# A change to a kernel

A Trainium2 kernel in raw Bass for eight cores. Each change is traced through the code before it is run; then its result is given, and at the end why.

## The inputs

The reference program's inputs, by name, type and shape, before any split over the cores:

~~~text
x: float32 [32, 100, 512]
ctx_4096: float32 [32, 1444, 512]
L0_attn_attn_qkvw: float32 [512, 1536]
L0_attn_attn_qkvb: float32 [1536]
L0_attn_attn_ow: float32 [512, 512]
L0_attn_attn_ob: float32 [512]
L0_xattn_wq: float32 [512, 512]
L0_xattn_wk: float32 [128, 512]
L0_xattn_wv: float32 [128, 512]
L0_xattn_wo: float32 [512, 512]
L0_xattn_ln_w: float32 [512]
L0_ffn_gate_wq: int32 [1792, 512]
L0_ffn_gate_scale: float32 [1792]
L0_ffn_up_wq: int32 [1792, 512]
L0_ffn_up_scale: float32 [1792]
L0_ffn_down_wq: int32 [512, 1792]
L0_ffn_down_scale: float32 [512]
~~~

## The kernel

This version passes the check below. Parts that the changes do not touch are left out, as marked.

~~~python
from contextlib import ExitStack
import concourse.bass as bass
from concourse import mybir
F32 = mybir.dt.float32
F32R = mybir.dt.float32r
I32 = mybir.dt.int32
ALU = mybir.AluOpType
ACT = mybir.ActivationFunctionType
AX = mybir.AxisListType
CORES, ALL_BATCHES = 8, 32
BATCH, SEQ, HID = ALL_BATCHES // CORES, 100, 512
TOK = BATCH * SEQ
CTX = 1444
HEADS, HD = 32, 16
KV = 8
REP = HEADS // KV
FFN = 1792
EARLY = 12
P = 128
CH = HID // P
EPS = 1e-5
SCALE = 0.25
VW = HD + 1
UN = [484, 480, 480]
UNITS = len(UN)
U0 = [sum(UN[:u]) for u in range(UNITS)]
UT = 4
KTN = [UN[k // UT] // UT for k in range(UNITS * UT)]
KT = len(KTN)
K0 = [sum(KTN[:k]) for k in range(KT)]
KTW, UW = max(KTN), max(UN)
TERMS = 3
STACK = TERMS * HD
PAIRS = 2
HALVES = KV // (2 * PAIRS)
GROUPS = 2 * PAIRS
PARTS = BATCH * HALVES
COLS = 2 * REP * SEQ
FULL, REST = divmod(COLS, P)
PER_PAIR = FULL * UNITS + 1
MAXIMA = PAIRS * PER_PAIR
UR = CTX // UNITS + 1
R0 = [0, UR, CTX - UR]
REST_COLS = (2 * UNITS - 1) * REST
MROW_DMAS = 2 * (PAIRS + 1)
KST_DMAS = 2 * TERMS
QST_DMAS = 2 * TERMS + TERMS
def triple(nc, out, lhs, rhs):
    last = None
    for n, ((ah, al), (bh, bl)) in enumerate(zip(lhs, rhs)):
        nc.tensor.matmul(out, ah, bh, start=n == 0, stop=False)
        nc.tensor.matmul(out, ah, bl, start=False, stop=False)
        last = nc.tensor.matmul(out, al, bh, start=False, stop=n == len(lhs) - 1)
    return last
def load_key_stacks(queue, keys, kparts, part, loaded):
    for group in range(2):
        for r, kind in enumerate((0, 0, 1)):
            at = STACK * group + HD * r
            src = kparts[kind].rearrange("(h a g d) k -> h g d a k", h=HALVES, a=PAIRS, g=2)
            queue.dma_start(keys[at:at + HD].bitcast(F32), src[part, group]).then_inc(loaded, 16)
def load_query_stacks(queue, queries, rest_queries, qparts, b, loaded):
    for group in range(2):
        for r, kind in enumerate((0, 1, 0)):
# ... lines 64 to 76 left out
def maximum(n):
    h, rest = divmod(n, MAXIMA)
    pair, rest = divmod(rest, PER_PAIR)
# ... lines 80 to 86 left out
        at = (UNITS - 1 - unit) * REST
# ... lines 88 to 95 left out
class Ring:
# ... lines 97 to 99 left out
    def bank(self, name):
        return self.uses[name] % self.banks
    def before(self, name):
# ... lines 103 to 108 left out
def encode_schedule():
    steps = [("inputs", 0), ("weights", 0, 0), ("inputs", 1), ("weights", 0, 1), ("weights", 1)]
    taken = 0
    reduced = 0
    queried = 0
    unread = []
    def maxima(count):
        nonlocal reduced
        end = min(reduced + count, MAXIMA)
        steps.extend([("max", n) for n in range(reduced, end)])
        if reduced < end == MAXIMA:
            steps.append(("turn_maxima", 0))
        reduced = end
    def read():
# ... lines 123 to 143 left out
    def early_queries():
# ... lines 145 to 167 left out
    for b in range(BATCH):
# ... lines 169 to 188 left out
        if b > 0:
            steps += [("normed_turned", b - 1)]
# ... lines 191 to 197 stand in the diff
    chunks(1)
    maxima(TAIL[1])
    steps += [("project", b)]
# ... lines 201 to 204 left out
    maxima(TAIL[3])
    steps += [("rms", b)]
    chunks(CHUNKS)
# ... lines 208 to 221 stand in the diff
    QUAD = (0, 2, 1, 3)
    CX = SPLIT_AHEAD + 1
    CF = 5
    with ExitStack() as ctx:
        def sb(name, shape, dt):
# ... lines 227 to 234 stand in the diff
        lnw_b = sb("lnw_b", [SEQ, HID], F32)
        ident = sb("ident", [P, P], F32)
# ... lines 237 to 252 stand in the diff
        otok = sb("otok", [SEQ, HID], F32)
        hn = otok
        oT_h = sb("oT_h", [P, CH, SEQ], F32R)
        oT_l = sb("oT_l", [P, CH, SEQ], F32R)
        q0_h, q0_l = oT_h, oT_l
        pmax = sb("pmax", [P, PAIRS, FULL, UNITS], F32)
# ... lines 259 to 268 stand in the diff
        rstd = sb("rstd", [SEQ, 1], F32)
        x1 = sb("x1", [SEQ, 2, HID], F32)
# ... lines 271 to 280 left out
        ps_x = ctx.enter_context(nc.psum_tensor("e_ps_x", [P, 2, 512], F32))
# ... lines 282 to 313 left out
        x_read = [sem(f"x_read{i}") for i in range(2)]
# ... lines 315 to 322 left out
        ssq_done = sem("ssq_done")
        me_done = sem("me_done")
# ... lines 325 to 332 stand in the diff
        qst0_ready = sem("qst0_ready")
        kst0_in = sem("kst0_in")
        qst0_in = sem("qst0_in")
        nmax_done = sem("nmax_done")
        mhi_done = sem("mhi_done")
# ... lines 338 to 344 stand in the diff
        CTX_HALF = 4
        def half_of(piece, h):
# ... lines 347 to 359 left out
        def wait_full(engine, step):
            engine.wait_ge(x_full[ring.bank(step)], ring.count(step))
        def wait_read(engine, step):
            engine.wait_ge(x_read[ring.bank(step)], ring.count(step))
# ... lines 364 to 367 left out
        def _(sp):
# ... lines 369 to 400 left out
            for step, *at in schedule:
# ... lines 402 to 425 left out
                elif step == "early_queries" and at[0] == CH - 1:
                    for m in range(CH):
                        wait_read(sp, ("early_queries", m))
                    for part, q in enumerate((q0_h, q0_l)):
                        sp.dma_start(qparts[part, 0].rearrange("c p t -> p c t"), q[:, :, :].bitcast(F32)).then_inc(q0_sent, 16)
                elif step == "load_queries":
                    sp.wait_ge(q0_sent, 2 * 16)
                    sp.wait_ge(qst0_ready, 2)
                    load_query_stacks(nc.sync, qst0, qrest0, qparts, 0, qst0_in)
                elif step == "turn_maxima":
# ... lines 436 to 452 stand in the diff
                i = ring.bank(step)
                if ring.before(step) > 0:
                    pe.wait_ge(x_read[i], ring.before(step))
# ... lines 456 to 460 left out
            def features(step, slot, tokens=slice(0, TOK)):
                out, full = use(step)
                some_features(out[:, tokens], step[1], slot, tokens).then_inc(full, 1)
# ... lines 464 to 471 left out
            def scores(b, n):
# ... lines 473 to 485 left out
            def turn(step):
# ... lines 487 to 502 left out
            def tokens(step):
# ... lines 504 to 537 left out
            for s in schedule:
# ... lines 539 to 557 left out
                elif step == "tokens_turned":
                    wait_read(pe, ("tokens", at[0], 1))
                    turn_rows(s, otok)
                elif step == "project":
                    wait_read(pe, ("tokens_turned", at[0]))
                    hidden(s, [(oT_h[:, c, :], oT_l[:, c, :]) for c in range(CH)], 1)
# ... lines 564 to 573 stand in the diff
                elif step == "max":
                    if at[0] == 0:
                        pe.wait_ge(kst0_in, 16 * KST_DMAS)
                        pe.wait_ge(qst0_in, 16 * QST_DMAS)
                    _, pair, tile, unit = maximum(at[0])
                    out, full = use(s)
                    scores_to_reduce(nc, out, qst0[:, pair, :], qrest0[:, pair, :], kst0[:, pair, :], tile, unit).then_inc(full, 1)
# ... lines 581 to 593 left out
        def _(act):
# ... lines 595 to 602 left out
            def turn(step):
# ... lines 604 to 608 left out
            for s in schedule:
# ... lines 610 to 658 left out
                elif step == "tokens_turned":
                    wait_full(act, s)
                    if at[0] > 0:
                        wait_full(act, ("project", at[0] - 1))
                    if at[0] == 2:
                        act.wait_ge(q0_sent, 2 * 16)
                    nc.scalar.copy(oT_h[:, :, :], tokens4(ps_x[:, ring.bank(s), :])).then_inc(oT_high, 1)
                elif step == "norm":
                    act.wait_ge(x1_done, at[0] + 1)
                    if at[0] > 0:
                        wait_full(act, ("normed_turned", at[0] - 1))
                    nc.scalar.activation(hn[:, :], x1[:, at[0] % 2, :], ACT.Square, scale=HID ** -0.5,
                                         accum_out=ssq[:, :]).then_inc(ssq_done, 1)
# ... lines 672 to 680 stand in the diff
                    nc.scalar.mul(q0_h[:, at[0], :], ps_x[:, ring.bank(s), 0:SEQ], SCALE).then_inc(q0_high, 1)
        @block.vector
        def _(dve):
            def weights(piece, *half):
                slot = piece % 2
                for h in half or range(2):
                    n = half_of(piece, h)
                    dve.wait_ge(w_high, n + 1)
                    nc.vector.tensor_tensor(w_l[:, slot, 2 * h:2 * h + 2, :], stage[:, n % 2, :].rearrange("p (c n) -> p c n", c=2),
                                            w_h[:, slot, 2 * h:2 * h + 2, :].bitcast(F32), ALU.subtract).then_inc(w_split, 1)
# ... lines 691 to 703 left out
            def turn(step):
# ... lines 705 to 709 left out
            def tokens(step):
# ... lines 711 to 721 left out
            for s in schedule:
# ... lines 723 to 777 left out
                elif step == "norm":
                    b = at[0]
                    dve.wait_ge(rstd_done, b + 1)
                    nc.vector.tensor_scalar(x1[:, b % 2, :], x1[:, b % 2, :], mv[:, 0:1], rstd[:, :], ALU.subtract, ALU.mult).then_inc(x1_done, 1)
                elif step == "rms":
                    b = at[0]
                    dve.wait_ge(rrms_done, b + 1)
                    if b > 0:
                        wait_full(dve, ("normed_turned", b - 1))
                    nc.vector.scalar_tensor_tensor(hn[:, :], x1[:, b % 2, :], rrms[:, :], lnw_b[:, :], ALU.mult, ALU.mult).then_inc(hn_done, 1)
                elif step == "normed_turned":
# ... lines 789 to 800 stand in the diff
                    nc.vector.scalar_tensor_tensor(q0_l[:, m, :], ps_x[:, ring.bank(s), 0:SEQ], SCALE, q0_h[:, m, :].bitcast(F32),
                                                   ALU.mult, ALU.subtract).then_inc(x_read[ring.bank(s)], 1)
                elif step == "max":
                    n = at[0]
                    _, pair, tile, unit = maximum(n)
                    scores = ps_x[:, ring.bank(s), :]
                    wait_full(dve, s)
                    if tile < FULL:
                        nc.vector.reduce_max(pmax[:, pair, tile, unit:unit + 1], scores[:, 0:UN[unit]], AX.X).then_inc(x_read[ring.bank(s)], 1)
# ... lines 810 to 829 left out
        def _(pool):
# ... lines 831 to 837 left out
            for step, *at in schedule:
# ... lines 839 to 853 left out
                elif step == "ctx_read":
# ... lines 855 to 859 left out
                    nc.gpsimd.tensor_tensor(kp_l[:, u % 2, 0:w], kp_l[:, u % 2, 0:w], kp_h[:, u % 2, 0:w].bitcast(F32),
                                            ALU.subtract).then_inc(kp_low, 1)
                elif step == "early_keys":
                    pool.wait_ge(w_split, 2 * len(pieces) + 1)
                    nc.gpsimd.memset(kst0[:, :, :].bitcast(F32), 1.0).then_inc(kst0_ready, 1)
                    pool.wait_ge(in_split, 2)
                    wait_read(pool, ("queries", CH - 1))
# ... lines 867 to 872 stand in the diff
                    pool.wait_ge(xb_in[b % 2], 16 * (b // 2 + 1))
                    nc.gpsimd.tensor_tensor(xb[:, b % 2, :], xb[:, b % 2, :], bout_b[:, :], ALU.add).then_inc(xb_done, 1)
                elif step == "project":
# ... lines 876 to 880 left out
                elif step == "norm":
                    b = at[0]
                    pool.wait_ge(ssq_done, b + 1)
# ... lines 884 to 890 stand in the diff
        def sem(name):
            return ctx.enter_context(nc.semaphore("c_" + name))
        HH = GROUPS * REP
# ... lines 894 to 900 stand in the diff
                                                          (("gate", gate_in), ("up", up_in), ("down", down_in))]
        STAGES = 3
        LOW_AT, FLAG_AT = 7 * KT + 4, 7 * KT + 9
        def square_at(i):
            return 8 + (i - CH) * 19 // 10
        def to_keep(i):
            kind, at, _ = PIECES[i]
            return kind == "wo" or kind != "down" and at < EARLY
        def kept(i):
# ... lines 910 to 916 stand in the diff
        pmax = sb("pmax", [P, 2, PAIRS, FULL, UNITS], F32)
        prest = sb("prest", [UNITS * REST, 2, PAIRS], F32)
        nmax = sb("nmax", [P, PAIRS * FULL], F32)
        nrest = sb("nrest", [PAIRS, REST], F32)
        mrow_h = sb("mrow_h", [PAIRS * FULL, P], F32R)
        mrow_l = sb("mrow_l", [PAIRS * FULL, P], F32R)
        mrest_h = sb("mrest_h", [PAIRS, REST], F32R)
        mrest_l = sb("mrest_l", [PAIRS, REST], F32R)
# ... lines 925 to 931 left out
        x1 = sb("x1", [SEQ, HID], F32)
# ... lines 933 to 938 left out
        stage = sb("stage", [P, STAGES, HID], I32)
        squares = sb("squares", [P, HID], F32)
        size = sb("size", [P, TILES * 3], F32)
        size_col = sb("size_col", [P, 1], F32)
# ... lines 943 to 948 stand in the diff
        ps_pv = ctx.enter_context(nc.psum_tensor("c_ps_pv", [P, 512], F32))
# ... lines 950 to 957 stand in the diff
        nmax_done = sem("nmax_done")
# ... lines 959 to 963 left out
        mrow_in = sem("mrow_in")
# ... lines 965 to 973 left out
        x1_in_sb = sem("x1_in")
# ... lines 975 to 988 left out
        size_most_done = sem("size_most_done")
# ... lines 990 to 996 stand in the diff
        def maxima_of(s):
            return next((h for h in range(1, PARTS) if taken_by(s - 2) < MAXIMA * (h + 1) <= taken_by(s - 1)), None)
        def step_work(s):
            h, k = divmod(s, KT)
            now = [("max", n) for n in taken(s)]
            parts = [now[0:1], now[1:2], now[2:3], now[3:]]
            if maxima_of(s):
                parts[1] = parts[1] + [("turn", maxima_of(s))]
            if k == 1 and h > 0:
                parts[2] = [("out", h - 1)] + parts[2]
            if h % HALVES == 0 and h > 0 and k in AFTER:
                parts[2] = [(AFTER[k], h // HALVES - 1)] + parts[2]
            if s in (LOW_AT, FLAG_AT):
                parts[2] = parts[2] + [("low" if s == LOW_AT else "flag", 0)]
            return parts
# ... lines 1012 to 1018 stand in the diff
        def load_piece(queue, i):
            kind, at, src = PIECES[i]
            if kind == "wo":
                queue.dma_start(stage[:, i % STAGES, :].bitcast(F32), wo[:, at, :]).then_inc(piece_in[i % STAGES], 16)
            else:
                queue.dma_start(stage[:, i % STAGES, :], src[at]).then_inc(piece_in[i % STAGES], 16)
        block = ctx.enter_context(nc.Block())
        @block.sync
        def _(sp):
            def load_keys(h):
                b, part = divmod(h, HALVES)
                if h >= SLOTS:
                    for i in range(PAIRS):
# ... lines 1032 to 1037 stand in the diff
                    for i in range(PAIRS):
                        sp.wait_ge(st_full[i], KT * HALVES * (b - QB + 1))
                load_query_stacks(nc.sync, qst[b % QB], qrest[b % QB], qparts, b, qst_in[b % QB])
            def load_maxima(h):
                b, part = divmod(h, HALVES)
                sp.wait_ge(mx_read, place["turn", h] + 1)
                sp.wait_ge(mrest_done, h)
                load_maxima_rows(nc.sync, qst[b % QB], part, (mrow_h, mrest_h), (mrow_l, mrest_l), mrow_in)
            def load_x1(b):
                if b > 0:
                    sp.wait_ge(mx_read, place["proj", b - 1] + 1)
                sp.dma_start(x1[:, :], x1_in[b]).then_inc(x1_in_sb, 16)
            def load_pieces(pieces):
                for i in pieces:
# ... lines 1052 to 1060 stand in the diff
            for h in range(PARTS):
                if h > 0 and h + SLOTS - 1 < PARTS:
                    load_keys(h + SLOTS - 1)
# ... lines 1064 to 1076 left out
        def _(pe):
            def to_bank(use):
                i = place[use]
                if i >= MX:
                    pe.wait_ge(mx_read, i - MX + 1)
                return i % MX
            def take_maximum(n):
                h, pair, tile, unit = maximum(n)
                b, part = divmod(h, HALVES)
                if n % MAXIMA == 0:
                    if b > 0:
                        pe.wait_ge(qst_in[b % QB], 16 * QST_DMAS * loads(b, QB))
                    pe.wait_ge(kst_in[h % SLOTS], 16 * KST_DMAS * loads(h, SLOTS))
                bank = to_bank(("max", n))
                if n % MAXIMA == 0 and h < SLOTS:
                    pe.wait_ge(k_ones[h], 1)
                rows = slice(0, P if b < QB else 2 * STACK)
# ... lines 1094 to 1099 stand in the diff
                nc.tensor.transpose(ps_mx[0:PAIRS * FULL, bank, 0:P], nmax[:, :], ident[:, :])
                nc.tensor.transpose(ps_mx[0:PAIRS, bank, P:P + UNITS * REST], prest[:, h % 2, :],
# ... lines 1102 to 1109 stand in the diff
                    done = nc.tensor.matmul(ps_st[0:KTN[k], pair, group, 0:REP * SEQ], kst[h % SLOTS][:, pair, K0[k]:K0[k] + KTN[k]],
                                            qst[h // HALVES % QB][:, h % HALVES * PAIRS + pair, group * REP * SEQ:(group + 1) * REP * SEQ],
                                            start=True, stop=True)
                done.then_inc(st_full[pair], 1)
            def values(s):
                h, k = divmod(s, KT)
                b, part = divmod(h, HALVES)
# ... lines 1117 to 1124 left out
            def turn_outputs(h):
# ... lines 1126 to 1135 left out
            def turn_tokens(b):
                pe.wait_ge(mx_read, place["out", HALVES * b + HALVES - 1] + 1)
                turn_rows(("o_turned", b), otok[:, :, :].rearrange("p a n -> p (a n)"), oT_full)
            def project(b):
                pe.wait_ge(mx_read, place["o_turned", b] + 1)
# ... lines 1141 to 1145 left out
            def turn_normed(b):
                pe.wait_ge(x2_done, b + 1)
# ... lines 1148 to 1157 stand in the diff
                    scores(s, 0)
                for kind, at in parts[0] + parts[1]:
                    fill[kind](at)
# ... lines 1161 to 1200 left out
        def _(dve):
            def take_maximum(n):
                h, pair, tile, unit = maximum(n)
# ... lines 1204 to 1207 left out
                if tile < FULL:
                    out, scores = pmax[:, h % 2, pair, tile, unit:unit + 1], ps_mx[:, bank, 0:UN[unit]]
                else:
                    out, scores = prest[:, h % 2, pair:pair + 1], ps_mx[0:UNITS * REST, bank, 0:UR]
                nc.vector.reduce_max(out, scores, AX.X).then_inc(mx_read, 1)
                if n % MAXIMA == MAXIMA - 1:
                    dve.wait_ge(mx_read, place["max", n] + 1)
                    if h > 1:
# ... lines 1216 to 1221 stand in the diff
                rest = ps_mx[0:PAIRS, bank, P:P + UNITS * REST].rearrange("p (u c) -> p c u", u=UNITS)
                dve.wait_ge(m_full, h)
                if h > 1:
                    dve.wait_ge(mrow_in, 16 * MROW_DMAS * (h - 1))
                nc.vector.tensor_copy(mrow_h[:, :], turned).then_inc(mhi_done, 1)
# ... lines 1227 to 1229 left out
                nc.vector.tensor_tensor(mrow_l[:, :], turned, mrow_h[:, :].bitcast(F32), ALU.subtract).then_inc(mx_read, 1)
# ... lines 1231 to 1233 left out
            def outputs(h):
# ... lines 1235 to 1240 left out
                b, part = divmod(h, HALVES)
# ... lines 1242 to 1246 left out
            def split_turned(step, full, high_done, high, low):
# ... lines 1248 to 1252 left out
                nc.vector.tensor_tensor(low, turned, high.bitcast(F32), ALU.subtract).then_inc(mx_read, 1)
            def split_tokens(b):
                if b > 0:
                    dve.wait_ge(proj_full, b)
# ... lines 1257 to 1262 stand in the diff
                dve.wait_ge(x1_in_sb, 16 * (b + 1))
                nc.vector.tensor_tensor(x2[:, b, :], ps_mx[0:SEQ, place["proj", b] % MX, :], x1[:, :], ALU.add).then_inc(mx_read, 1)
                dve.wait_ge(mx_read, place["proj", b] + 1)
                nc.vector.bn_stats(stats[:, :], x2[:, b, :]).then_inc(stats_done, 1)
# ... lines 1267 to 1270 left out
            def norm(b):
                dve.wait_ge(rstd_done, b + 1)
                nc.vector.tensor_scalar(x2[:, b, :], x2[:, b, :], mv[:, 0:1], rstd[:, :], ALU.subtract, ALU.mult).then_inc(x2_done, 1)
# ... lines 1274 to 1276 left out
            def low_parts_flag(_):
                dve.wait_ge(size_in, 16)
# ... lines 1279 to 1287 stand in the diff
        def _(pool):
            identity(nc, pool, ident[:, :], zeroed).then_inc(const_done, 1)
# ... lines 1290 to 1292 left out
            for slot in range(2, SLOTS):
                nc.gpsimd.memset(kst[slot][2 * STACK:P].bitcast(F32), 1.0).then_inc(k_ones[slot], 1)
                pool.wait_ge(k_ones[slot], 1)
            for b in range(1, QB):
                nc.gpsimd.memset(qrest[b][:, :, :].bitcast(F32), 0.0).then_inc(q_zeroed[b], 1)
                nc.gpsimd.memset(qst[b][:, :, :].bitcast(F32), 0.0).then_inc(q_zeroed[b], 1)
            def keep(i):
# ... lines 1300 to 1305 stand in the diff
                piece = stage[:, i % STAGES, :].bitcast(F32)
                nc.gpsimd.tensor_copy(wo_h[:, at, :], piece).then_inc(wo_high, 1)
                pool.wait_ge(wo_high, at + 1)
                nc.gpsimd.tensor_tensor(wo_l[:, at, :], piece, wo_h[:, at, :].bitcast(F32), ALU.subtract).then_inc(piece_kept, 1)
# ... lines 1310 to 1321 left out
                if to_keep(i):
                    keep(i)
# ... lines 1324 to 1330 stand in the diff
        def sem(name):
            return ctx.enter_context(nc.semaphore("f_" + name))
        TILES = FFN // P
        PIECES = 3
        STAGES = 4
        WEIGHTS = []
        for tile in range(TILES):
            WEIGHTS.append(("down", tile))
            late = EARLY + tile // 2
            if late < TILES:
# ... lines 1341 to 1347 stand in the diff
        gs = sb("gs", [P, TILES], F32)
        us = sb("us", [P, TILES], F32)
        ds = sb("ds", [SEQ, HID], F32)
# ... lines 1351 to 1390 left out
                return late_h[:, ("gate", "up").index(kind), tile - EARLY, :]
            return (gate_h if kind == "gate" else up_h)[:, tile, :]
# ... lines 1393 to 1396 left out
            return range(ready["down", tile] - 1, ready.get(("down", tile + 1), len(WEIGHTS) + 1) - 1)
# ... lines 1398 to 1431 left out
        def _(pe):
            def tiles(low):
# ... lines 1434 to 1438 left out
                def features(out, tile, piece):
                    w_high, w_low = weights(tile, piece)
                    for c in range(CH):
                        cols = slice(c * P, (c + 1) * P)
                        nc.tensor.matmul(out, w_high[:, cols], x2T_h[:, c, :], start=c == 0, stop=False)
                        done = nc.tensor.matmul(out, w_high[:, cols], x2T_l[:, c, :], start=False, stop=not low and c == CH - 1)
                        if low:
                            done = nc.tensor.matmul(out, w_low[:, cols], x2T_h[:, c, :], start=False, stop=c == CH - 1)
                    return done
# ... lines 1448 to 1452 left out
                def outputs(tile):
                    w_high, w_low = weights(tile, 2)
                    pe.wait_ge(hid_split, tile + 1)
                    for b in range(BATCH):
                        tokens = slice(b * SEQ, (b + 1) * SEQ)
                        first, last = tile == 0, tile == TILES - 1
# ... lines 1459 to 1549 left out
def program(nc, x, xT, ctxT, wqkv, bqk, bv, wout, bout, wqT, lnw, wkvT, head_mask, wo, gate, gscale, up, uscale, down, dscale, y):
    def scratch(name, shape, dt):
        return nc.dram_tensor(name, shape, dt, kind="Internal").ap()
    x1 = scratch("x1_scratch", (BATCH, SEQ, HID), F32)
    qparts = scratch("qparts_scratch", (2, BATCH, CH, P, SEQ), F32)
    kparts = scratch("kparts_scratch", (BATCH, 2, P, CTX), F32)
    low = scratch("low_scratch", (P, 1), F32)
    with ExitStack() as ctx:
        def sb(name, shape, dt):
            return ctx.enter_context(nc.sbuf_tensor(name, shape, dt))
        vaug = sb("vaug", [KTW, BATCH, KT, KV, VW], F32)
        with ExitStack() as before:
# ... lines 1562 to 1567 stand in the diff
            xT_f = early("e_xT_f", [P, CH, TOK])
            bv_b = early("e_bv_b", [SEQ, HID])
            bqk_b = early("e_bqk_b", [P, 2 * CH])
            mask = early("e_mask", [P, 2])
# ... lines 1572 to 1586 stand in the diff
    from concourse.bass_utils import run_bass_kernel_spmd
    a = {name: np.asarray(value) for name, value in inputs.items()}
# ... lines 1589 to 1591 left out
    x, ctx = a["x"], a["ctx_4096"]
# ... lines 1593 to 1608 left out
        "gate": a["L0_ffn_gate_wq"].reshape(tiles, P, CH, P).transpose(0, 3, 2, 1).reshape(tiles, P, HID),
        "gscale": a["L0_ffn_gate_scale"].reshape(tiles, P).T,
        "up": a["L0_ffn_up_wq"].reshape(tiles, P, CH, P).transpose(0, 3, 2, 1).reshape(tiles, P, HID),
        "uscale": a["L0_ffn_up_scale"].reshape(tiles, P).T,
        "down": a["L0_ffn_down_wq"].T.reshape(tiles, P, HID),
# ... lines 1614 to 1617 left out
    for name, value in {**per_core, **shared}.items():
        for core in range(CORES):
            maps[core][name] = np.ascontiguousarray(value[core] if name in per_core else value)
        args.append(nc.dram_tensor(name, maps[0][name].shape, mybir.dt.from_np(value.dtype), kind="ExternalInput").ap())
    args.append(nc.dram_tensor("y", (BATCH, SEQ, HID), F32, kind="ExternalOutput").ap())
# ... lines 1623 to 1625 left out
~~~

## The check

Each version is built for the chip and then run in the instruction-level simulator with its race detector on. The run must end, and the outputs must be finite and agree with the reference within bounds. A version can fail by a data race, a semaphore race, a deadlock, NaN or inf, wrong values, a read of memory that it has not written, or a refusal by the build. The simulator fills memory that was never written with NaN and refuses most reads of bytes that still belong to an earlier tile.

## Change 1, to the kernel above

~~~diff
--- before.py
+++ after.py
@@ -191,7 +191,7 @@
         if b == 1:
             steps.append(("early_keys",))
     b = BATCH - 1
-    steps += [("tokens", b, 0), ("tokens", b, 1)]
+    steps += [("tokens", b, 0), ("tokens", b, 1), ("second_keys",)]
     chunks(1)
     maxima(TAIL[0])
     steps += [("tokens_turned", b)]
@@ -208,14 +208,13 @@
     read()
     maxima(TAIL[4])
     steps += [("ctx_turned", BATCH * UNITS - 1), ("normed_turned", b)]
-    for m in range(CH):
-        steps.append(("query_parts", m))
-        maxima(-(-(MAXIMA - reduced) // (CH - m)))
+    assert reduced == MAXIMA
     return steps
-def encode(nc, x, xT, ctxT, wqkv, bqk, bv, wout, bout, wqT, lnw, wkvT, head_mask, stage, xT_f, bv_b, bqk_b, mask, vaug, kst0, qst0, qrest0, x1_out, qparts, kparts):
+def encode(nc, x, xT, ctxT, wqkv, bqk, bv, wout, bout, wqT, lnw, wkvT, head_mask, stage, xT_f, bv_b, bqk_b, mask, prob, xT_h, xT_l, w_h, w_l, xb,
+           vaug, kst0, kst1, qst0, qrest0, mrow_h, mrow_l, mrest_h, mrest_l, kst1_in, kst1_ones, mrow_in, x1_out, qparts, kparts):
     schedule = encode_schedule()
     ring = Ring([s for s in schedule if s[0] in ("keys", "queries", "values", "turn", "tokens", "tokens_turned", "project",
-                                                "normed_turned", "query_parts", "ctx_turned", "early_queries", "max", "turn_maxima")], 2)
+                                                "normed_turned", "ctx_turned", "early_queries", "max", "turn_maxima")], 2)
     CTX_UNITS = BATCH * UNITS
     HALF_HEADS = HEADS // 2
     QUADS = HALF_HEADS // 4
@@ -227,8 +226,6 @@
             return ctx.enter_context(nc.sbuf_tensor("e_" + name, shape, dt))
         def sem(name):
             return ctx.enter_context(nc.semaphore("e_" + name))
-        w_h = sb("w_h", [P, 2, CH, HID], F32R)
-        w_l = sb("w_l", [P, 2, CH, HID], F32R)
         wkv_h = sb("wkv_h", [P, CH, 2 * P], F32R)
         wkv_l = sb("wkv_l", [P, CH, 2 * P], F32R)
         bout_b = sb("bout_b", [SEQ, HID], F32)
@@ -237,16 +234,10 @@
         zeros = sb("zeros", [1, P], F32)
         half = sb("half", [SEQ, 1], F32)
         eps = sb("eps", [SEQ, 1], F32)
-        xT_h = sb("xT_h", [P, CH, TOK], F32R)
-        xT_l = sb("xT_l", [P, CH, TOK], F32R)
-        xb = sb("xb", [SEQ, 2, HID], F32)
         qT = sb("qT", [P, CH, TOK], F32)
         kdiag = sb("kdiag", [P, CH, 2, TOK], F32)
-        q_h = kdiag[:, :, 0, :].bitcast(F32R)
-        q_l = qT
         vself = sb("vself", [SEQ, BATCH, HEADS, VW], F32)
         smax = sb("smax", [SEQ, 2, HALF_HEADS], F32)
-        prob = sb("prob", [SEQ, 2, HALF_HEADS, SEQ], F32)
         pT = sb("pT", [SEQ, 2, 4, SEQ], F32)
         oT = sb("oT", [P, 2, 4 * SEQ], F32)
         rsum = sb("rsum", [SEQ, HEADS], F32)
@@ -259,10 +250,6 @@
         prest = sb("prest", [UNITS * REST, PAIRS], F32)
         nmax = sb("nmax", [P, PAIRS * FULL], F32)
         nrest = sb("nrest", [PAIRS, REST], F32)
-        mrows = prob[0:PAIRS * FULL, 0, :, :].rearrange("p h k -> p (h k)").bitcast(F32R)
-        mrow_h, mrow_l = mrows[:, 0:P], mrows[:, P:2 * P]
-        mrest_h = sb("mrest_h", [PAIRS, REST], F32R)
-        mrest_l = sb("mrest_l", [PAIRS, REST], F32R)
         stats = sb("stats", [SEQ, 6], F32)
         mv = sb("mv", [SEQ, 2], F32)
         ve = sb("ve", [SEQ, 1], F32)
@@ -325,8 +312,6 @@
         rrms_done = sem("rrms_done")
         hn_done = sem("hn_done")
         hT_high = sem("hT_high")
-        q_high = sem("q_high")
-        q_sent = sem("q_sent")
         q0_high = sem("q0_high")
         q0_sent = sem("q0_sent")
         kst0_ready = sem("kst0_ready")
@@ -338,7 +323,6 @@
         nrest_done = sem("nrest_done")
         mrest_high = sem("mrest_high")
         mrest_done = sem("mrest_done")
-        mrow_in = sem("mrow_in")
         pieces = [wqkv[:, :, HID:2 * HID], wqkv[:, :, 0:HID], wqkv[:, :, 2 * HID:3 * HID], wout, wqT]
         before = [None, None, ("keys", CH - 1), ("queries", CH - 1), ("values", BATCH - 1)]
         first_use = {("keys", 0): 0, ("queries", 0): 1, ("values", 0): 2, ("project", 0): 3, ("early_queries", 0): 4}
@@ -436,17 +420,12 @@
                     wait_read(sp, ("turn_maxima", 0))
                     sp.wait_ge(mrest_done, 1)
                     load_maxima_rows(nc.sync, qst0, 0, (mrow_h, mrest_h), (mrow_l, mrest_l), mrow_in)
-                elif step == "query_parts":
-                    m = at[0]
-                    wait_read(sp, ("query_parts", m))
-                    for part, q in enumerate((q_h[:, m].bitcast(F32), q_l[:, m, :])):
-                        sp.dma_start(qparts[part, 1:, m].rearrange("b p t -> p b t"), q[:, SEQ:TOK].rearrange("p (b t) -> p b t", t=SEQ)
-                                     ).then_inc(q_sent, 16)
+                elif step == "second_keys":
+                    sp.wait_ge(kst1_ones, 1)
+                    load_key_stacks(nc.sync, kst1, kparts[0], 1, kst1_in)
             for i in range(2):
                 sp.wait_ge(x1_sent[i], 16 * (BATCH // 2))
                 sp.wait_ge(kp_sent[i], 2 * 16 * (CTX_UNITS // 2))
-            sp.wait_ge(q_sent, 2 * 16 * CH)
-            sp.wait_ge(mrow_in, 16 * MROW_DMAS)
         @block.tensor
         def _(pe):
             def use(step):
@@ -564,10 +543,6 @@
                 elif step == "normed_turned":
                     pe.wait_ge(hn_done, at[0] + 1)
                     turn_rows(s, hn)
-                elif step == "query_parts":
-                    for b in range(1, BATCH):
-                        wait_read(pe, ("normed_turned", b))
-                    features(s, 0, slice(SEQ, TOK))
                 elif step == "early_queries":
                     wait_read(pe, ("normed_turned", 0))
                     features(s, 0, batch(0))
@@ -672,9 +647,6 @@
                 elif step == "normed_turned":
                     wait_full(act, s)
                     nc.scalar.copy(xT_h[:, :, batch(at[0])], tokens4(ps_x[:, ring.bank(s), :])).then_inc(hT_high, 1)
-                elif step == "query_parts":
-                    wait_full(act, s)
-                    nc.scalar.mul(q_h[:, at[0], SEQ:TOK], ps_x[:, ring.bank(s), SEQ:TOK], SCALE).then_inc(q_high, 1)
                 elif step == "early_queries":
                     wait_full(act, ("project", 1))
                     wait_full(act, s)
@@ -789,12 +761,6 @@
                     dve.wait_ge(hT_high, at[0] + 1)
                     nc.vector.tensor_tensor(xT_l[:, :, batch(at[0])], tokens4(ps_x[:, ring.bank(s), :]),
                                             xT_h[:, :, batch(at[0])].bitcast(F32), ALU.subtract).then_inc(x_read[ring.bank(s)], 1)
-                elif step == "query_parts":
-                    m = at[0]
-                    dve.wait_ge(q_high, m + 1)
-                    nc.vector.scalar_tensor_tensor(q_l[:, m, SEQ:TOK], ps_x[:, ring.bank(s), SEQ:TOK], SCALE,
-                                                   q_h[:, m, SEQ:TOK].bitcast(F32), ALU.mult, ALU.subtract
-                                                   ).then_inc(x_read[ring.bank(s)], 1)
                 elif step == "early_queries":
                     m = at[0]
                     dve.wait_ge(q0_high, m + 1)
@@ -867,6 +833,9 @@
                     wait_read(pool, ("values", BATCH - 1))
                     nc.gpsimd.memset(qst0[:, :, :].bitcast(F32), 0.0).then_inc(qst0_ready, 1)
                     nc.gpsimd.memset(qrest0[:, :, :].bitcast(F32), 0.0).then_inc(qst0_ready, 1)
+                elif step == "second_keys":
+                    wait_full(pool, ("turn", BATCH - 1, 1, QUADS - 1))
+                    nc.gpsimd.memset(kst1[:, :, :].bitcast(F32), 1.0).then_inc(kst1_ones, 1)
                 elif step == "scores" and at[1] == 1:
                     b = at[0]
                     pool.wait_ge(const_in, 3 * 16)
@@ -884,7 +853,7 @@
                     nc.gpsimd.tensor_tensor(me[:, :], ssq[:, :], eps[:, :], ALU.add).then_inc(me_done, 1)
                     pool.wait_ge(me_done, b + 1)
                     nc.gpsimd.tensor_tensor(rrms[:, :], me[:, :], half[:, :], ALU.pow).then_inc(rrms_done, 1)
-def attend(nc, vaug, kst0, qst0, qrest0, qparts, kparts, x1_in, wo, gate_in, up_in, down_in, size_scratch, x2, x2T_h, x2T_l, gate_h, up_h, low_flag):
+def attend(nc, vaug, kst0, kst1, qst0, qrest0, kst1_in, kst1_ones, first_mrow_in, xT_h, xT_l, wq_h, wq_l, qparts, kparts, x1_in, wo, gate_in, up_in, down_in, size_scratch, x2, x2T_h, x2T_l, gate_h, up_h, low_flag):
     with ExitStack() as ctx:
         def sb(name, shape, dt):
             return ctx.enter_context(nc.sbuf_tensor("c_" + name, shape, dt))
@@ -894,7 +863,7 @@
         SLOTS = 3
         STEPS = PARTS * KT
         LEAD = 5
-        LATE = 1
+        AHEAD = 8
         QB = 2
         TILES = FFN // P
         PIECES = [("wo", c, None) for c in range(CH)] + [(kind, tile, src) for tile in range(TILES) for kind, src in
@@ -910,7 +879,7 @@
             return sum(to_keep(n) for n in range(i + 1))
         LARGE = float(2 ** 23)
         MX = 3
-        kst = [kst0] + [sb(f"kst{i}", [P, PAIRS, CTX], F32R) for i in range(1, SLOTS)]
+        kst = [kst0, kst1] + [sb(f"kst{i}", [P, PAIRS, CTX], F32R) for i in range(2, SLOTS)]
         qst = [qst0] + [sb(f"qst{b}", [P, KV // 2, COLS], F32R) for b in range(1, QB)]
         qrest = [qrest0] + [sb(f"qrest{b}", [P, KV // 2, REST_COLS], F32R) for b in range(1, QB)]
         prob = sb("prob", [KTW, 2, GROUPS, REP * SEQ], F32)
@@ -943,6 +912,7 @@
         size_row = sb("size_row", [1, P], F32)
         size_most = sb("size_most", [1, 1], F32)
         ident = sb("ident", [P, P], F32)
+        q_h, q_l = x2T_h, x2T_l
         zeros = qrest0[0:1, :, :].rearrange("p a n -> p (a n)")
         ps_st = ctx.enter_context(nc.psum_tensor("c_ps_st", [P, PAIRS, 2, 512], F32))
         ps_mx = ctx.enter_context(nc.psum_tensor("c_ps_mx", [P, MX, 512], F32))
@@ -950,8 +920,11 @@
         zeroed = sem("zeroed")
         const_done = sem("const_done")
         q_zeroed = [sem(f"q_zeroed{b}") for b in range(QB)]
-        k_ones = [sem(f"k_ones{i}") for i in range(SLOTS)]
-        kst_in = [sem(f"kst_in{i}") for i in range(SLOTS)]
+        k_ones = [None, kst1_ones] + [sem(f"k_ones{i}") for i in range(2, SLOTS)]
+        kst_in = [sem("kst_in0"), kst1_in] + [sem(f"kst_in{i}") for i in range(2, SLOTS)]
+        f_full = sem("f_full")
+        q_high = sem("q_high")
+        q_sent = sem("q_sent")
         qst_in = [sem(f"qst_in{b}") for b in range(QB)]
         mx_full = sem("mx_full")
         mx_read = sem("mx_read")
@@ -990,7 +963,7 @@
         low_flag_done = sem("low_flag_done")
         def taken_by(s):
             if s < KT - LEAD:
-                return MAXIMA + max(0, -(-(s + 1 - LATE) * MAXIMA // (KT - LEAD - LATE)))
+                return MAXIMA + AHEAD + max(0, -(-(s + 1) * (MAXIMA - AHEAD) // (KT - LEAD)))
             return min(PARTS * MAXIMA, MAXIMA + -(-(s + 1 + LEAD) * MAXIMA // KT))
         def taken(s):
             return range(taken_by(s - 1), taken_by(s))
@@ -1012,7 +985,10 @@
         AFTER = {2: "o_turned", 4: "proj", 6: "norm", 7: "x2_turned"}
         NO_BANK = ("norm", "low", "flag")
         last = [("out", PARTS - 1)] + [(kind, BATCH - 1) for kind in AFTER.values()]
-        in_turn = [use for s in range(STEPS) for part in step_work(s) for use in part] + last
+        first = []
+        for m in range(CH):
+            first += [("features", m)] + [("max", MAXIMA + m * AHEAD // CH + n) for n in range(AHEAD // CH)]
+        in_turn = first + [use for s in range(STEPS) for part in step_work(s) for use in part] + last
         place = {use: i for i, use in enumerate(use for use in in_turn if use[0] not in NO_BANK)}
         def loads(n, slots):
             return n // slots + (n % slots > 0)
@@ -1032,6 +1008,8 @@
                         sp.wait_ge(st_full[i], KT * (h - SLOTS + 1))
                 load_key_stacks(nc.sync, kst[h % SLOTS], kparts[b], part, kst_in[h % SLOTS])
             def load_queries(b):
+                if b == 1:
+                    sp.wait_ge(q_sent, 2 * 16 * CH)
                 if b < QB:
                     sp.wait_ge(q_zeroed[b], 2)
                 else:
@@ -1052,9 +1030,15 @@
                     if i >= STAGES:
                         sp.wait_ge(piece_kept, i - STAGES + 1)
                     load_piece(nc.sync, i)
-            load_keys(1)
+            def send_queries(m):
+                sp.wait_ge(mx_read, place["features", m] + 1)
+                for part, q in enumerate((q_h, q_l)):
+                    sp.dma_start(qparts[part, 1:, m].rearrange("b p t -> p b t"),
+                                 q[:, m, SEQ:TOK].bitcast(F32).rearrange("p (b t) -> p b t", t=SEQ)).then_inc(q_sent, 16)
             load_pieces(range(STAGES))
             load_keys(2)
+            for m in range(CH):
+                send_queries(m)
             load_queries(1)
             load_x1(0)
             load_pieces(range(STAGES, STAGES + CH))
@@ -1094,6 +1078,11 @@
                 at = part * PAIRS + pair
                 scores_to_reduce(nc, ps_mx[:, bank, :], qst[b % QB][rows, at, :], qrest[b % QB][rows, at, :], kst[h % SLOTS][rows, pair, :],
                                  tile, unit).then_inc(mx_full, 1)
+            def features(m):
+                bank = to_bank(("features", m))
+                at = slice(m * P, (m + 1) * P)
+                triple(nc, ps_mx[:, bank, 0:TOK - SEQ], [(wq_h[:, c, at], wq_l[:, c, at]) for c in range(CH)],
+                       [(xT_h[:, c, SEQ:TOK], xT_l[:, c, SEQ:TOK]) for c in range(CH)]).then_inc(f_full, 1)
             def turn_maxima(h):
                 pe.wait_ge(nmax_done, h)
                 bank = to_bank(("turn", h))
@@ -1102,8 +1091,11 @@
                                     ident[0:UNITS * REST, 0:UNITS * REST]).then_inc(m_full, 1)
             def scores(s, pair):
                 h, k = divmod(s, KT)
-                if k == 0 and pair == 0 and h > 0:
-                    pe.wait_ge(mrow_in, 16 * MROW_DMAS * h)
+                if k == 0 and pair == 0:
+                    if h == 0:
+                        pe.wait_ge(first_mrow_in, 16 * MROW_DMAS)
+                    else:
+                        pe.wait_ge(mrow_in, 16 * MROW_DMAS * h)
                 if s > 0:
                     pe.wait_ge(exp_done[pair], s)
                 for group in range(2):
@@ -1148,10 +1140,12 @@
                 turn_rows(("x2_turned", b), x2[:, b, :], x2T_full)
             def nothing(at):
                 pass
-            fill = {"max": take_maximum, "turn": turn_maxima, "out": turn_outputs, "o_turned": turn_tokens, "proj": project,
+            fill = {"features": features, "max": take_maximum, "turn": turn_maxima, "out": turn_outputs, "o_turned": turn_tokens, "proj": project,
                     "x2_turned": turn_normed, "norm": nothing, "low": nothing, "flag": nothing}
             pe.wait_ge(const_done, 3)
             nc.tensor.matmul(ps_pv[:, 0:REP * SEQ], zeros[:, 0:P], zeros[:, 0:REP * SEQ], start=True, stop=True)
+            for kind, at in first:
+                fill[kind](at)
             for s in range(STEPS + 1):
                 parts = step_work(s) if s < STEPS else [[]] * 4
                 if s < STEPS:
@@ -1216,6 +1210,13 @@
                         dve.wait_ge(m_full, h - 1)
                     nc.vector.tensor_reduce(nmax[:, :].rearrange("p (a t) -> p a t", a=PAIRS), pmax[:, h % 2], AX.X, ALU.max,
                                             negate=True).then_inc(nmax_done, 1)
+            def split_features(m):
+                scores = ps_mx[:, place["features", m] % MX, 0:TOK - SEQ]
+                dve.wait_ge(f_full, m + 1)
+                nc.vector.tensor_scalar(q_h[:, m, SEQ:TOK], scores, SCALE, None, ALU.mult).then_inc(q_high, 1)
+                dve.wait_ge(q_high, m + 1)
+                nc.vector.scalar_tensor_tensor(q_l[:, m, SEQ:TOK], scores, SCALE, q_h[:, m, SEQ:TOK].bitcast(F32),
+                                               ALU.mult, ALU.subtract).then_inc(mx_read, 1)
             def split_maxima(h):
                 bank = place["turn", h] % MX
                 turned = ps_mx[0:PAIRS * FULL, bank, 0:P]
@@ -1257,6 +1258,8 @@
                 split_turned(("o_turned", b), oT_full, oT_high, oT_h[:, :, :], oT_l[:, :, :])
             def split_normed(b):
                 tokens = slice(b * SEQ, (b + 1) * SEQ)
+                if b == 0:
+                    dve.wait_ge(q_sent, 2 * 16 * CH)
                 split_turned(("x2_turned", b), x2T_full, x2T_high, x2T_h[:, :, tokens], x2T_l[:, :, tokens])
             def residual(b):
                 dve.wait_ge(proj_full, b + 1)
@@ -1279,9 +1282,8 @@
                 nc.vector.reduce_max(size_most[:, :], size_row[:, :], AX.X).then_inc(size_most_done, 1)
                 dve.wait_ge(size_most_done, 1)
                 nc.vector.tensor_scalar(low_flag[:, :], size_most[:, :], LARGE, None, ALU.is_gt).then_inc(low_flag_done, 1)
-            read = {"max": take_maximum, "turn": split_maxima, "out": outputs, "o_turned": split_tokens, "proj": residual,
+            read = {"features": split_features, "max": take_maximum, "turn": split_maxima, "out": outputs, "o_turned": split_tokens, "proj": residual,
                     "norm": norm, "x2_turned": split_normed, "low": low_parts, "flag": low_parts_flag}
-            nc.vector.memset(kst[1][2 * STACK:P].bitcast(F32), 1.0).then_inc(k_ones[1], 1)
             for kind, at in in_turn:
                 read[kind](at)
         @block.gpsimd
@@ -1300,6 +1302,8 @@
                 kind, at, _ = PIECES[i]
                 pool.wait_ge(piece_in[i % STAGES], 16 * (i // STAGES + 1))
                 if kind != "wo":
+                    if at == 0:
+                        pool.wait_ge(f_full, CH)
                     high = gate_h if kind == "gate" else up_h
                     nc.gpsimd.tensor_copy(high[:, at, :], stage[:, i % STAGES, :]).then_inc(piece_kept, 1)
                     return
@@ -1324,7 +1328,7 @@
             for b in range(BATCH):
                 if before_piece(b) == len(PIECES):
                     deviation(b)
-def feed_forward(nc, y, x2, x2T_h, x2T_l, gate_h, up_h, low_flag, gate_in, gscale, up_in, uscale, down_in, dscale, y_out):
+def feed_forward(nc, y, down_h, x2, x2T_h, x2T_l, gate_h, up_h, low_flag, gate_in, gscale, up_in, uscale, down_in, dscale, y_out):
     with ExitStack() as ctx:
         def sb(name, shape, dt):
             return ctx.enter_context(nc.sbuf_tensor("f_" + name, shape, dt))
@@ -1341,7 +1345,6 @@
                 WEIGHTS.append((("gate", "up")[tile % 2], late))
         ready = {weight: n + 1 for n, weight in enumerate(WEIGHTS)}
         stage = sb("stage", [P, STAGES, HID], I32)
-        down_h = sb("down_h", [P, TILES, HID], F32R)
         late_h = sb("late_h", [P, 2, TILES - EARLY, HID], F32R)
         raw = sb("raw", [P, 2, PIECES, HID], I32)
         lows = sb("lows", [P, 2, PIECES, HID], F32R)
@@ -1562,6 +1565,7 @@
             def early(name, shape):
                 return before.enter_context(nc.sbuf_tensor(name, shape, F32))
             y_sb = early("y_sb", [SEQ, BATCH, HID])
+            down_h = before.enter_context(nc.sbuf_tensor("f_down_h", [P, FFN // P, HID], F32R))
         with ExitStack() as before:
             stage = early("e_stage", [P, 2, 2 * HID])
             early("e_unused", [P, PAIRS * CTX - 2 * 2 * HID])
@@ -1572,15 +1576,36 @@
         kst0 = sb("kst0", [P, PAIRS, CTX], F32R)
         qst0 = sb("qst0", [P, KV // 2, COLS], F32R)
         qrest0 = sb("qrest0", [P, KV // 2, REST_COLS], F32R)
-        encode(nc, x, xT, ctxT, wqkv, bqk, bv, wout, bout, wqT, lnw, wkvT, head_mask, stage, xT_f, bv_b, bqk_b, mask, vaug, kst0, qst0, qrest0, x1, qparts, kparts)
+        with ExitStack() as before:
+            prob = early("e_prob", [SEQ, 2, HEADS // 2, SEQ])
+        kst1 = sb("kst1", [P, PAIRS, CTX], F32R)
+        mrow_h = sb("mrow0_h", [PAIRS * FULL, P], F32R)
+        mrow_l = sb("mrow0_l", [PAIRS * FULL, P], F32R)
+        mrest_h = sb("mrest0_h", [PAIRS, REST], F32R)
+        mrest_l = sb("mrest0_l", [PAIRS, REST], F32R)
+        kst1_in = ctx.enter_context(nc.semaphore("kst1_in"))
+        kst1_ones = ctx.enter_context(nc.semaphore("kst1_ones"))
+        mrow_in = ctx.enter_context(nc.semaphore("mrow0_in"))
+        with ExitStack() as before:
+            xT_h = before.enter_context(nc.sbuf_tensor("e_xT_h", [P, CH, TOK], F32R))
+            xT_l = before.enter_context(nc.sbuf_tensor("e_xT_l", [P, CH, TOK], F32R))
+            w_h = before.enter_context(nc.sbuf_tensor("e_w_h", [P, 2, CH, HID], F32R))
+            w_l = before.enter_context(nc.sbuf_tensor("e_w_l", [P, 2, CH, HID], F32R))
+            xb = early("e_xb", [SEQ, 2, HID])
+        gate_h = sb("gate_h", [P, EARLY, HID], F32R)
+        up_h = sb("up_h", [P, EARLY, HID], F32R)
+        with ExitStack() as before:
+            early("e_over", [P, 2 * CH * TOK + 4 * CH * HID + 2 * HID - 2 * EARLY * HID])
+            encode(nc, x, xT, ctxT, wqkv, bqk, bv, wout, bout, wqT, lnw, wkvT, head_mask, stage, xT_f, bv_b, bqk_b, mask, prob, xT_h, xT_l,
+                   w_h, w_l, xb, vaug, kst0, kst1, qst0, qrest0, mrow_h, mrow_l, mrest_h, mrest_l, kst1_in, kst1_ones, mrow_in,
+                   x1, qparts, kparts)
         x2 = sb("x2", [SEQ, BATCH, HID], F32)
         x2T_h = sb("x2T_h", [P, CH, TOK], F32R)
         x2T_l = sb("x2T_l", [P, CH, TOK], F32R)
-        gate_h = sb("gate_h", [P, EARLY, HID], F32R)
-        up_h = sb("up_h", [P, EARLY, HID], F32R)
         low_flag = sb("low_flag", [1, 1], I32)
-        attend(nc, vaug, kst0, qst0, qrest0, qparts, kparts, x1, wo, gate, up, down, low, x2, x2T_h, x2T_l, gate_h, up_h, low_flag)
-        feed_forward(nc, y_sb, x2, x2T_h, x2T_l, gate_h, up_h, low_flag, gate, gscale, up, uscale, down, dscale, y)
+        attend(nc, vaug, kst0, kst1, qst0, qrest0, kst1_in, kst1_ones, mrow_in, xT_h, xT_l, w_h[:, 0], w_l[:, 0], qparts, kparts, x1, wo,
+               gate, up, down, low, x2, x2T_h, x2T_l, gate_h, up_h, low_flag)
+        feed_forward(nc, y_sb, down_h, x2, x2T_h, x2T_l, gate_h, up_h, low_flag, gate, gscale, up, uscale, down, dscale, y)
 def kernel(**inputs):
     import numpy as np
     import concourse.bacc as bacc
~~~

### Trace

1. Hunks in order.
- Schedule: adds `("second_keys",)` after the last tokens, drops `query_parts`, asserts `reduced == MAXIMA`.
- `encode`: w_h, w_l, xT_h, xT_l, xb, prob, mrow and mrest become arguments. The q_high, q_sent and mrow_in semaphores leave. SP loads kst1, Pool fills it with ones, and two end waits go.
- `attend`: takes kst1, its two semaphores, the first mrow semaphore and the query operands. `LATE` becomes `AHEAD = 8`. It adds `features`, `split_features` and `send_queries`, with q_h, q_l laid on x2T_h, x2T_l.
- `split_normed` waits q_sent, `keep` waits f_full, and the DVE memset of kst[1] goes.
- `feed_forward`: down_h is passed in. `program`: new overlays.

2. Overlay of down_h, in bytes from the end of vaug. kst0 is 2·1444·4 = 11552, qst0 4·800·4 = 12800 and qrest0 4·160·4 = 2560, so kst1 spans 26912 to 38464. y_sb (8192) plus down_h (14·512·4 = 28672) end at 36864, below the mrow tiles. The users of kst0 to kst1 are in `attend`, an earlier block.

3. Overlay of prob. prob is 2·16·100·4 = 12800 bytes; kst1 + mrow (2·512) + mrest (2·128) = 12832. xT_h is placed after the larger end. kst1 covers slot 0 and most of slot 1; the mrow and mrest tiles cover the tail of slot 1.
Could Pool's memset meet a late reader? It waits `wait_full(pool, ("turn", BATCH - 1, 1, QUADS - 1))`, the last quad of the last half. The Trainium skill's TensorE page states that matmuls complete in program order, so earlier transposes are finished too, and each follows the exp that wrote its input. The exact turn order is left out.
The mrow writes come in `turn_maxima`, after the vector engine has consumed later tokens and maxima. Those are produced on PE behind the same transposes.

4. Overlay of gate_h and up_h. The early tiles hold 1600+1600+4096+4096+1024 = 12416 words; gate and up hold 12288. The filler is 3200+8192+1024−12288 = 128 words, positive. Encode's own tiles start after it.
In `attend`, x2 begins at word 12288, inside the unused tail of xb. The weights and xT end at 11392, so only gate_h and up_h cover them.
Does Pool overwrite them early? gate tile 0 comes before any other gate or up tile, and `pool.wait_ge(f_full, CH)` needs 4. f_full is incremented by the last matmul of each `triple`, so all operand reads are over. wo pieces go to wo_h and down pieces are not kept.

5. Query operands. wqT is piece 4, slot 4 % 2 = 0, matching `w_h[:, 0], w_l[:, 0]`; no later piece overwrites it. xT holds normed values for all batches after `("normed_turned", b)`. The removed `query_parts` waits on those steps are replaced by the block boundary. The output is 300 columns, under the 512 limit. Operands are F32R pairs as before.

6. kst1 handover. SP waits `kst1_ones >= 1`, then six DMAs raise kst1_in to 96. `attend` for h=1 waits 16·6·loads(1,3) = 96, and h=4 waits 192. k_ones[1] is the same semaphore. Rows 96 to 127 keep the ones.
kparts[0] must have landed. kst0 is loaded from the same batch earlier; its wait is left out. SP does not wait for kst1 or mrow at the end, but both semaphores belong to `program`.

7. First maxima rows. `scores` at h=0 now waits `first_mrow_in` for 16·6 = 96 before either pair. Maxima of h=1 read qst0 with part 1 (indices 2, 3), while the loads pass part 0; PE reads other columns. The mrow0 source tiles are persistent and not reused by `attend`.

8. Counts. MAXIMA is 38. `first` takes 38..45, two after each feature. taken_by(-1) = 46, taken_by(0) = 46+ceil(30/7) = 51, taken_by(5) = 72, taken_by(6) = 76, taken_by(7) = 38+ceil(494/12) = 80. No gap or repeat; turn 1 falls at s=7, before scores at s=12.
Places: features 0 is 0 (bank 0), max 38 and 39 are 1 and 2, features 1 is 3 (bank 0, waits mx_read ≥ 1). features 3 is place 9, bank 0, waiting mx_read ≥ 7. DVE runs `in_turn`, and each of these uses adds one to mx_read.

9. `split_features` waits f_full ≥ m+1, writes q_h, waits q_high, then writes q_l with mx_read. Thus mx_read also proves q_h. The PSUM source and SBUF second input are legal. `send_queries` issues 2·4 DMAs, 128 in all. `load_queries(1)` waits 128 before reading qparts, and `split_normed(0)` waits 128 before x2T is overwritten.

10. Deadlock question. SP blocks in `send_queries` before later pieces. PE features need const_done, DVE's mx_read and kst1_in, none of which follows that SP point. Pool waits f_full after its zeroing. Encode's new Pool wait points to an earlier schedule step, and SP's new wait to Pool's memset in the same step. No cycle in the printed lines.

11. Does the assert hold? It now needs the TAIL counts, with earlier calls, to reach 38, and the deleted loop used to finish any remainder. TAIL is left out, so this stays open.

12. Space. In `attend`, kst1 only moves, and four mrow tiles add 1280 bytes. `feed_forward` loses 28672 and gains 12832. The `attend` total includes left-out tiles and cannot be formed, though the printed ones are large.

13. Neighbours and signatures. The removed DVE memset fed only k_ones[1]. Call argument orders match for `encode`, `attend` and `feed_forward`.

14. Nothing printed fails. The riskiest new access is Pool writing gate_h over xT and wq, closed by `pool.wait_ge(f_full, CH)`; next is the kst1 memset over prob, closed by the wait on the last turn. The remaining doubt is a build refusal from the assert or `attend` space. The forecast is a pass.

Verdict before the run: it passes the check (chance of passing: 75 in 100).

### Result

The version passed the check. It also gave the right result on a Trainium2 chip.

## Why change 1 passed

A near version failed with a data race:

~~~text
RaceCondition: Serialization hazard (Pool instruction with Q7 core 6 writing SBUF partitions 96-111 then Pool instruction with Q7 core 0 writing SBUF partitions 96-111): the earlier instruction is Pool instruction #110 and engine Pool is only synchronized with Pool instructions through #107 when the current instruction issues; two Q7 cores both reading, or both writing, the same 16 SBUF partitions at the same time can corrupt data and hang the Pool engine (seen on trn2 hardware). Make the Pool engine wait for the earlier instruction's completion before it issues the current one.
Earlier instruction:
[cut]
~~~

From that version to this one:

~~~diff
--- before.py
+++ after.py
@@ -422,5 +422,5 @@
                     load_maxima_rows(nc.sync, qst0, 0, (mrow_h, mrest_h), (mrow_l, mrest_l), mrow_in)
                 elif step == "second_keys":
-                    wait_full(sp, ("turn", BATCH - 1, 1, QUADS - 1))
+                    sp.wait_ge(kst1_ones, 1)
                     load_key_stacks(nc.sync, kst1, kparts[0], 1, kst1_in)
             for i in range(2):
@@ -836,5 +836,5 @@
                 elif step == "second_keys":
                     wait_full(pool, ("turn", BATCH - 1, 1, QUADS - 1))
-                    nc.gpsimd.memset(kst1[2 * STACK:P].bitcast(F32), 1.0).then_inc(kst1_ones, 1)
+                    nc.gpsimd.memset(kst1[:, :, :].bitcast(F32), 1.0).then_inc(kst1_ones, 1)
                 elif step == "scores" and at[1] == 1:
                     b = at[0]
~~~

The near version broke at the new Pool memset of `kst1`. The settled rule is that in a Pool compute instruction the Q7 cores are counted from the operand's start partition, and two different cores both reading, or both writing, the same 16 partitions need a completion wait or an explicit drain between the instructions.

`STACK` is 48, so the near version's `kst1[2 * STACK:P]` starts at partition 96 and core 0 writes 96–111. The message says an earlier Pool instruction, #110, wrote those partitions with core 6, as an operand starting at 0 does. Pool was synchronized only through #107. The wait on the last turn is a wait on PE; it gave Pool no completion of #110. Which code line #110 is was cut from the message.

This version writes `kst1[:, :, :]`, which starts at 0. Each core then returns to its own partitions, and the reported pairing is gone.

The wider memset also writes partitions 0–95, which `load_key_stacks` fills by DMA. Hence SP's wait becomes `sp.wait_ge(kst1_ones, 1)`. With the old SP wait on the turn alone, memset and DMA would be unordered on those rows (not run). Rows 96–127 keep the ones.

The trace in hindsight. The forecast was right, but the deciding hazard was not tested. Steps 3 and 14 order the memset only against readers of `prob`; no step looks at the memset's start partition or its Pool neighbours. Step 6 does quote the SP wait that orders the keys after the ones.

Step 2 is false in "The users of kst0 to kst1 are in `attend`": `encode` also uses `kst0`, `qst0`, `qrest0` and loads `kst1`. Both blocks precede `feed_forward`, so its conclusion stands.

The result settles step 11's assert and step 12's space. Steps 3 and 6 rested partly on left-out lines (turn order, the `kparts` wait), as did 11 and 12.

To carry over. When a Pool memset is added, compare its start partition with those of neighbouring Pool instructions that touch the same partitions, and look for a completion wait where they differ. If the memset is widened to start at 0, order it before any DMA that fills the newly covered rows.
